# A change to a kernel

A Trainium2 kernel in raw Bass. Each change is traced through the code before it is run; then its result is given, and at the end why.

## The inputs

From the reference program:

~~~python
kernel_name = 'mk_cond_seq_d1_seqx_r8_fb9be7'
~~~

The reference program's inputs, by name, type and shape:

~~~text
x: float32 [32, 128, 144]
cond_1152: float32 [32, 144]
L0_cond_Wq: float32 [144, 144]
L0_cond_Wk: float32 [144, 144]
L0_cond_Wv: float32 [144, 144]
L0_cond_Wp: float32 [144, 144]
L0_cond_bp: float32 [144]
L0_cond_W1: float32 [144, 576]
L0_cond_b1: float32 [576]
L0_cond_W2: float32 [576, 144]
L0_cond_b2: float32 [144]
L0_cond_Wa: float32 [144, 864]
L0_cond_ba: float32 [864]
~~~

## The kernel

This version passes the check below. Parts that the changes do not touch are left out, as marked.

~~~python
from contextlib import ExitStack
import numpy as np
import concourse.bass as bass
from concourse import mybir
F32 = mybir.dt.float32
F32R = mybir.dt.float32r
BF16 = mybir.dt.bfloat16
ALU = mybir.AluOpType
ACT = mybir.ActivationFunctionType
AX = mybir.AxisListType
NB, T, D = 32, 128, 144
H = 16
HD = D // H
# ... lines 14 to 16 left out
KA = 128
KB = D - KA
HH = H // 2
FC = (FF + 127) // 128
FL = FF - (FC - 1) * 128
MASKED = -3.0e38
# ... lines 23 to 28 stand in the diff
    mod_dram = nc.dram_tensor("modulation", [NB, 6 * D], F32, kind="Internal").ap()
    ctx = ExitStack()
    with ctx:
        def sb(name, shape, dt=F32):
            return ctx.enter_context(nc.sbuf_tensor(name, shape, dt))
        def sem(name):
            return ctx.enter_context(nc.semaphore(name))
        def view(t, offset, dims, parts=128):
            width = int(np.prod(t.shape[1:]))
            return bass.AP(t, offset, [[width, parts], *dims])
        def slot_pair(p, q, k):
            offset, step = slots(q, k)
            return view(stack[p], offset, [[step, 2], [HS, H], [1, HD]])
# ... lines 42 to 48 stand in the diff
        w1_tail = sb("w1_tail", [3 * KB, FF])
# ... lines 50 to 55 left out
        wp_a = sb("wp_a", [128, D])
        wp_b = sb("wp_b", [KB + 1, D])
# ... lines 58 to 78 left out
        bcg = [sb(f"bcg{p}", [128, D]) for p in range(2)]
# ... lines 80 to 82 left out
        y3 = [sb(f"y3{p}", [128, YW], F32R) for p in range(2)]
# ... lines 84 to 94 stand in the diff
        ctxn = sb("ctxn", [128, D + 1])
        backT = sb("backT", [128, 2, 128])
        gated = sb("gated", [128, D])
        hT = [sb(f"hT{p}", [128, FC, 256]) for p in range(2)]
        gated2 = [sb(f"gated2{t}", [128, D]) for t in range(2)]
        bank = [ctx.enter_context(nc.psum_tensor(f"bank{i}", [128, 512], F32)) for i in range(8)]
        B_XT, B_QKV, B_QKT, B_CTX = 0, 1, 2, 7
# ... lines 102 to 108 stand in the diff
            "identities consts vconsts cond_act cond_T condT_ev mod_mm mod_ev weights w1_high w1_split "
# ... lines 110 to 132 stand in the diff
        block = ctx.enter_context(nc.Block())
        @block.sync
        def _(sp):
# ... lines 136 to 140 left out
            sp.dma_start(wa_a[:, :], Wa[0:KA, :]).then_inc(s["wa_in"], 16)
            sp.dma_start(wa_b[0:KB, :], Wa[KA:D, :]).then_inc(s["wa_in"], 16)
            sp.dma_start(wa_b[KB:KB + 1, :], ba.unsqueeze(0)).then_inc(s["wa_in"], 16)
# ... lines 144 to 146 left out
            for n, w in enumerate((Wq, Wk, Wv)):
                sp.dma_start(wqkv[:, n * D:(n + 1) * D], w[0:KA, :]).then_inc(s["wqkv_in"], 16)
# ... lines 149 to 152 left out
            sp.dma_start(wp_a[:, :], Wp[0:KA, :]).then_inc(s["wp_in"], 16)
            sp.dma_start(wp_b[0:KB, :], Wp[KA:D, :]).then_inc(s["wp_in"], 16)
            sp.dma_start(wp_b[KB:KB + 1, :], bp.unsqueeze(0)).then_inc(s["wp_in"], 16)
            sp.wait_ge(s["mod_out0"], 16)
# ... lines 157 to 174 stand in the diff
            load_x(3)
            sp.dma_start(w1[:, :], W1[0:KA, :]).then_inc(s["w1_in"], 16)
            sp.dma_start(w1_tail[:, :], thrice(W1, FF)).then_inc(s["w1_in"], 16)
            sp.dma_start(w2[:, 0:FC - 1, :], W2[0:(FC - 1) * 128, :].rearrange("(c p) d -> p c d", p=128))\
                .then_inc(s["w2_in"], 16)
            sp.dma_start(w2[0:FL, FC - 1, :], W2[(FC - 1) * 128:FF, :]).then_inc(s["w2_in"], 16)
            sp.dma_start(w2[FL:FL + 1, FC - 1, :], b2.unsqueeze(0)).then_inc(s["w2_in"], 16)
            with nc.allow_non_contiguous_dma(reason="the bias of the hidden layer, one element a partition"):
# ... lines 183 to 188 stand in the diff
            def load2(j, t):
                b = 2 * j + t
                if due(b - 1):
                    sp.wait_ge(s["ym2_ready"], b - 1)
                sp.dma_start(bcm[t][:, :], row(b, 3 * D, 2 * D)).then_inc(s[f"bc2_in{t}"], 16)
            def gate2(j, t):
# ... lines 195 to 197 left out
                sp.dma_start(bcg[t][:, :], row(b, 5 * D, D)).then_inc(s[f"bcg_in{t}"], 16)
            sp.wait_ge(s["mod_out1"], 16)
            sp.wait_ge(s["ym_ready"], NB)
# ... lines 201 to 223 left out
            sp.wait_ge(s["out_done"], 16 * NPAIR)
        @block.gpsimd
        def _(pool):
            g = nc.gpsimd
            g.memset(identf[:, :], 0.0)
            g.memset(identb[:, :], 0.0).then_inc(s["identities"], 1)
            pool.wait_ge(s["identities"], 1)
            for m in (identf, identb):
                last = g.affine_select(out=m[:, :], in_=m[:, :], compare_op=ALU.not_equal, fill=1.0, base=0,
# ... lines 233 to 254 stand in the diff
                pool.wait_ge(s[arrived], count)
                pool.wait_ge(s[ready], b + 1)
                g.tensor_tensor(ts[p][:, :], tn[p][:, :], bcm[p][:, D:2 * D], ALU.mult).then_inc(s[scaled], 1)
                pool.wait_ge(s[scaled], b + 1)
                g.tensor_tensor(ym[p][:, :], ts[p][:, :], bcm[p][:, 0:D], ALU.add).then_inc(s[ym_ready], 1)
                pool.wait_ge(s[ym_ready], b + 1)
                if due(used_count):
                    pool.wait_ge(s[used], used_count)
                standing()
                g.tensor_scalar(y3[p][:, 0:D], ym[p][:, :], 1.0, 0.0, ALU.mult, ALU.add).then_inc(s[yhi], 1)
                g.tensor_scalar(y3[p][:, Y_HI_B:Y_HI_B + KB], ym[p][:, KA:D], 1.0, 0.0, ALU.mult, ALU.add)
                pool.wait_ge(s[yhi], b + 1)
                g.tensor_tensor(y3[p][:, Y_LO_B:Y_LO_B + KB], ym[p][:, KA:D], y3[p][:, KA:D].bitcast(F32),
# ... lines 268 to 279 stand in the diff
                mid = slot_pair(p, 2, 2)
                g.tensor_scalar(mid, r, 1.0, 0.0, ALU.mult, ALU.add).then_inc(s["mid_ready"], 1)
# ... lines 282 to 289 stand in the diff
                                base=0, pattern=[[0, HH], [1, 128]], channel_multiplier=-1)\
                    .then_inc(s["p_ready"], 1)
            def split_w1():
# ... lines 293 to 300 left out
                g.tensor_tensor(w1_rest[2 * KB:3 * KB, :], w1_tail[2 * KB:3 * KB, :],
                                w1_rest[2 * KB:3 * KB, :].bitcast(F32), ALU.subtract)\
                    .then_inc(s["w1_split"], 1)
                pool.wait_ge(s["w1_split"], 1)
# ... lines 305 to 329 stand in the diff
        def _(act):
# ... lines 331 to 339 left out
            a.copy(condT[0:KB + 1, 1, :], bank[0][0:KB + 1, NB:2 * NB]).then_inc(s["condT_ev"], 1)
            deviation(1, 0, XG)
            for n in range(2):
                dst = mod[:, n * 3 * D:(n + 1) * 3 * D].rearrange("p (n d) -> p n d", n=3)
                src = bank[1 + n][0:NB, 0:3 * D].rearrange("p (n d) -> p n d", n=3)
# ... lines 345 to 375 stand in the diff
                        act.wait_ge(s["pv_done"], 2 * b + h - 1)
# ... lines 377 to 417 stand in the diff
                    n = 128 if c < FC - 1 else FL
                    act.wait_ge(s["w1_done"], FC * j + c + 1)
                    if c == 0:
                        if due(2 * j - 2):
                            act.wait_ge(s["w2_done"], 2 * j - 2)
# ... lines 423 to 431 stand in the diff
            with act.Fori(1, NPAIR // 2) as k:
# ... lines 433 to 435 left out
        def _(dve):
            v = nc.vector
            v.memset(cond_silu[:, D:D + 1], 1.0)
# ... lines 439 to 445 stand in the diff
                for b in range(n * XG, (n + 1) * XG):
                    last = v.bn_stats(st1[:, b, :], xr[:, b, :])
                last.then_inc(s["stats"], 1)
# ... lines 449 to 460 left out
            def inverse_deviation(times, lo, hi):
                g = slice(lo, hi)
                base = 4 * (times - 1)
# ... lines 464 to 469 left out
                dve.wait_ge(s["nchain"], base + 3)
                v.reciprocal(rstd[:, g], rsd[:, g]).then_inc(s["nchain"], 1)
                dve.wait_ge(s["nchain"], base + 4)
                v.tensor_scalar(rstd[:, g], rstd[:, g], 2.0, None, ALU.mult).then_inc(s["norm_ready"], 1)
                dve.wait_ge(s["norm_ready"], 2 * times - 1)
                v.scalar_tensor_tensor(out=nmr[:, g], in0=mean_sum[:, g], scalar=-0.5, in1=rstd[:, g],
                                       op0=ALU.mult, op1=ALU.mult).then_inc(s["norm_ready"], 1)
                dve.wait_ge(s["norm_ready"], 2 * times)
            def normalize(b, p, name, used):
                if due(b - 1):
                    dve.wait_ge(s[used], b - 1)
# ... lines 481 to 488 stand in the diff
                hi = slot_pair(p, 0, 0)
# ... lines 490 to 545 stand in the diff
            dve.wait_ge(s["stats"], 1)
# ... lines 547 to 555 left out
            v.tensor_tensor(wqkv_rest[2 * KB:3 * KB, :], wqkv_tail[2 * KB:3 * KB, :],
                            wqkv_rest[2 * KB:3 * KB, :].bitcast(F32), ALU.subtract).then_inc(s["weights"], 1)
# ... lines 558 to 571 left out
            def evacuate_y2(j, q):
                for t in range(2):
                    b = 2 * j + t
                    dve.wait_ge(s["xT2_done"], b + 1)
                    if t == 0:
                        if due(FC * j - FC):
                            dve.wait_ge(s["w1_done"], FC * j - FC)
                    v.tensor_copy(yT[q][:, 0:2, t * 128:(t + 1) * 128],
# ... lines 580 to 618 stand in the diff
                for t in range(2):
                    b = 2 * j + t
                    dve.wait_ge(s["w2_done"], b + 1)
                    dve.wait_ge(s[f"bcg_in{t}"], 16 * (NPAIR + 1) + 16 * j)
# ... lines 623 to 646 left out
        def _(pe):
            mmul = nc.tensor.matmul
            tr = nc.tensor.transpose
# ... lines 650 to 653 left out
            tr(bank[0][0:KB + 1, NB:2 * NB], cond_silu[:, KA:D + 1], identf[0:NB, 0:NB]).then_inc(s["cond_T"], 1)
            pe.wait_ge(s["condT_ev"], 1)
            pe.wait_ge(s["wa_in"], 48)
            for n in range(2):
                cols = slice(n * 3 * D, (n + 1) * 3 * D)
                mmul(bank[1 + n][0:NB, 0:3 * D], condT[:, 0, :], wa_a[:, cols], start=True, stop=False)
                mmul(bank[1 + n][0:NB, 0:3 * D], condT[0:KB + 1, 1, :], wa_b[:, cols],
                     start=False, stop=True).then_inc(s["mod_mm"], 1)
            def transpose_y(dst, src):
# ... lines 663 to 674 stand in the diff
                dst = bank[B_QKV][:, 0:3 * D]
                mmul(dst, yT[p][:, 0, 0:128], wqkv_hi[:, :], start=True, stop=False)
                mmul(dst, yT[p][:, 0, 0:128], wqkv_lo[:, :], start=False, stop=False)
# ... lines 678 to 685 stand in the diff
                    if due(b):
                        pe.wait_ge(s["kTev"], b)
                else:
                    pe.wait_ge(s["qTev"], b + 1)
                dst = bank[B_QKT][:, :].bitcast(BF16)
                for j in range(HH):
# ... lines 692 to 702 stand in the diff
                    last_max = 4 * b + 2 * h + n - 1
                    if due(last_max):
                        pe.wait_ge(s["max_done"], last_max)
                    mmul(bank[k][:, :].rearrange("p (h t) -> p h t", t=128), identb[:, :],
                         mask[:, :].unsqueeze(1).to_broadcast([128, HH // 2, 128]),
# ... lines 708 to 773 stand in the diff
            front_x(0, 1)
            pe.wait_ge(s["weights"], 2)
            pe.wait_ge(s["mod_ev"], 4)
# ... lines 777 to 811 stand in the diff
                    if due(b - 1):
                        pe.wait_ge(s["yT2_ready"], b - 1)
                    transpose_y(bank[t], y3[t]).then_inc(s["xT2_done"], 1)
            def expand(j, q, chunks):
                pe.wait_ge(s["yT2_ready"], 2 * j + 2)
                for c in chunks:
                    n = 128 if c < FC - 1 else FL
                    f = slice(c * 128, c * 128 + n)
                    dst = bank[H_BANK[c]][0:n, 0:256]
                    before = FC * j + c - 2 if c >= 3 else FC * (j - 1) + (FC - 1, FC, 3)[c]
                    if due(before):
                        pe.wait_ge(s["silu_done"], before)
                    mmul(dst, w1_hi[:, f], yT[q][:, 0, :], start=True, stop=False)
                    mmul(dst, w1_hi[:, f], yT[q][:, 1, :], start=False, stop=False)
                    mmul(dst, w1_lo[:, f], yT[q][:, 0, :], start=False, stop=False)
                    mmul(dst, w1_rest[:, f], yT[q][0:3 * KB, 2, :], start=False, stop=True)\
                        .then_inc(s["w1_done"], 1)
            def contract(j, q):
                for t in range(2):
# ... lines 831 to 833 left out
                    for c in range(FC):
# ... lines 835 to 837 left out
                        last = mmul(bank[5 + t][:, 0:D], hT[q][0:n, c, t * 128:(t + 1) * 128], w2[0:n, c, :],
                                    start=(c == 0), stop=(c == FC - 1))
                    last.then_inc(s["w2_done"], 1)
            def pair(j, q, front):
                expand(j, q, range(FC))
                if front:
# ... lines 844 to 864 stand in the diff
                pair(2 * k + 1, 1, True)
# ... lines 866 to 884 left out
~~~

## The check

Each version is built for the chip and then run in the instruction-level simulator with its race detector on. The run must end, and the outputs must be finite and agree with the reference within bounds. A version can fail by a data race, a semaphore race, a deadlock, NaN or inf, wrong values, a read of memory that it has not written, or a refusal by the build. The simulator fills memory that was never written with NaN and refuses most reads of bytes that still belong to an earlier tile.

## Change 1, to the kernel above

~~~diff
--- before.py
+++ after.py
@@ -23,6 +23,7 @@
 Y_LO_B, Y_HI_B, Y_LO_A = D, D + KB, D + 2 * KB
 YW = D + 2 * KB + KA
 HS = 64
+M_ROW = 6 * HD
 def slots(q, k):
     return q * HD, H * HS + (k - q) * HD
 def build(nc, x, cond, Wq, Wk, Wv, Wp, bp, W1, b1, W2, b2, Wa, ba, out):
@@ -42,7 +43,6 @@
         identf = sb("identf", [128, 128])
         identb = sb("identb", [128, 128], BF16)
         mask = sb("mask", [128, 128], BF16)
-        pick = sb("pick", [128, HH, 128], BF16)
         wqkv = sb("wqkv", [128, 3 * D])
         wqkv_tail = sb("wqkv_tail", [3 * KB, 3 * D])
         w1 = sb("w1", [128, FF])
@@ -84,11 +84,11 @@
         yT = [sb(f"yT{p}", [128, 3, 256], F32R) for p in range(2)]
         stack = [sb(f"stack{p}", [128, 2 * H * HS], BF16) for p in range(2)]
         resid = [sb(f"resid{p}", [128, 2 * D]) for p in range(2)]
-        vx = [sb(f"vx{p}", [128, H, HD + 1]) for p in range(2)]
-        qkT = [sb(f"qkT{p}", [128, 2, HH, 128], BF16) for p in range(2)]
+        vx = [sb(f"vx{u}", [128, H, HD + 1]) for u in range(4)]
+        qkT = [sb(f"qkT{u}", [128, 2, HH, 128], BF16) for u in range(4)]
         mx = sb("mx", [128, 2, HH])
-        mm = [sb(f"mm{h}", [128, 128], BF16) for h in range(2)]
-        mT = [sb(f"mT{h}", [128, 128], BF16) for h in range(2)]
+        mm = [sb(f"mm{h}", [128, 2, 2, HH // 2], BF16) for h in range(2)]
+        mT = [sb(f"mT{h}", [2 * HH, 128], BF16) for h in range(2)]
         P = [sb(f"P{h}", [128, HH, 128]) for h in range(2)]
         ctxT = sb("ctxT", [128, 4, 128])
         rden = sb("rden", [128, H])
@@ -102,7 +102,7 @@
         S_BANK = (3, 4)
         ST_BANK = (5, 6)
         H_BANK = (2, 3, 4, 2, 3)
-        m_slot = (bank[B_XT][:, 384:448].bitcast(BF16), bank[B_QKV][:, 448:512].bitcast(BF16))
+        m_slot = (bank[B_XT][0:2 * HH, 384:448].bitcast(BF16), bank[B_QKV][0:2 * HH, 448:512].bitcast(BF16))
         s = {n: sem(n) for n in (
             "x_in0 x_in1 x_in2 x_in3 cond_in wa_in wqkv_in w1_in wp_in w2_in b1_in "
             "mod_out0 mod_out1 bcm_in0 bcm_in1 bcg_in0 bcg_in1 out_done "
@@ -110,23 +110,23 @@
             "stats moments ve_ready sd_ready nchain norm_ready "
             "t_ready scaled ym_ready yhi_ready y_ready xT_done yT_ready qkv_done qk_high v_ready resid_ready "
             "mid_ready stack_ready dup_ready qT_done kT_done qTev kTev "
-            "s_done max_done mhi mm_ready mT_done mT_ev st_done exp_done p_ready pv_done "
+            "s_done max_done mhi mm_ready mT_done mT_ev m_placed0 m_placed1 st_done exp_done p_ready pv_done "
             "ctxT_ev tok_done rden_ready ctxn_ready back_done back_ev wp_done gated_read x1_ready stats2 "
             "bc2_in0 bc2_in1 t2_ready scaled2 ym2_ready yhi2_ready y2_ready xT2_done yT2_ready w1_done silu_done w2_done "
             "gated2_ready result_ready").split()}
         def due(count):
             return not (isinstance(count, int) and count <= 0)
-        def later(i, p, d):
-            return i + (p + d) // 2, (p + d) % 2
+        def later(i, u, d):
+            return i + (u + d) // 4, (u + d) % 4
         def sequences(eng, step):
-            step(0, 0, False, 3)
-            step(0, 1, True, 3)
-            step(1, 0, True, 3)
-            with eng.Fori(1, (NB - 4) // 2) as i:
-                step(i, 1, True, 3)
-                step(i + 1, 0, True, 3)
-            for b in range(NB - 3, NB):
-                step(b // 2, b % 2, True, NB - 1 - b)
+            for b in range(4):
+                step(0, b, min(b, 2), 3)
+            with eng.Fori(1, NB // 4 - 1) as i:
+                for u in range(4):
+                    step(i, u, 2, 3)
+            for b in range(NB - 4, NB + 1):
+                step(b // 4, b % 4, 2, NB - 1 - b)
+        LAST = (NB // 4 - 1, 3)
         XG = NB // 4
         NEARLY = NB - 4
         NPAIR = NB // 2
@@ -157,18 +157,33 @@
             def row(b, lo, n):
                 return mod_dram[bass.ds(b, 1), lo:lo + n].to_broadcast([128, n]) if not isinstance(b, int) \
                     else mod_dram[b:b + 1, lo:lo + n].to_broadcast([128, n])
-            def load_modulation(i, p):
-                b = 2 * i + p
+            def load_modulation(i, u):
+                b, p = 4 * i + u, u % 2
                 if due(b - 1):
                     sp.wait_ge(s["ym_ready"], b - 1)
                 sp.dma_start(bcm[p][:, :], row(b, 0, 2 * D)).then_inc(s[f"bcm_in{p}"], 16)
-            def step(i, p, tail, more):
-                b = 2 * i + p
-                if more >= 2:
-                    load_modulation(*later(i, p, 2))
+            def load_gate(i, u):
+                b, p = 4 * i + u, u % 2
                 if due(b - 1):
                     sp.wait_ge(s["gated_read"], b - 1)
                 sp.dma_start(bcg[p][:, :], row(b, 2 * D, D)).then_inc(s[f"bcg_in{p}"], 16)
+            def place_maxima(i, u, h):
+                b = 4 * i + u
+                sp.wait_ge(s["mT_ev"], 2 * b + h + 1)
+                for n in range(2):
+                    for w in range(2):
+                        r = 64 * n + M_ROW + w
+                        c = (2 * n + w) * HH // 2
+                        sp.dma_start(qkT[u][r:r + 1, 0, h * HH // 2:(h + 1) * HH // 2, :],
+                                     mT[h][c:c + HH // 2, :]).then_inc(s[f"m_placed{h}"], 16)
+            def step(i, u, behind, more):
+                if behind >= 1:
+                    load_gate(*later(i, u, -1))
+                if more >= 0:
+                    place_maxima(i, u, 0)
+                    place_maxima(i, u, 1)
+                if more >= 3:
+                    load_modulation(*later(i, u, 3))
             load_modulation(0, 0)
             load_modulation(0, 1)
             load_x(2)
@@ -183,6 +198,7 @@
                 sp.dma_start(b1c[:, 0:FC - 1], b1[0:(FC - 1) * 128].rearrange("(c p) -> p c", p=128))\
                     .then_inc(s["b1_in"], 16)
                 sp.dma_start(b1c[0:FL, FC - 1:FC], b1[(FC - 1) * 128:FF].unsqueeze(1)).then_inc(s["b1_in"], 16)
+            load_modulation(0, 2)
             sp.wait_ge(s["mod_ev"], 4)
             sp.dma_start(mod_dram[:, 3 * D:6 * D], mod[:, 3 * D:6 * D]).then_inc(s["mod_out1"], 16)
             sequences(sp, step)
@@ -233,22 +249,13 @@
                                        pattern=[[-1, 128]], channel_multiplier=1)
             last.then_inc(s["identities"], 1)
             g.memset(mask[:, :], 0.0)
-            g.memset(pick[:, :, :], 0.0)
-            g.memset(mm[0][:, :], 0.0)
-            g.memset(mm[1][:, :], 0.0)
             g.memset(ctxn[:, D:D + 1], 1.0)
-            g.memset(vx[0][:, :, :], 1.0)
-            g.memset(vx[1][:, :, :], 1.0).then_inc(s["consts"], 1)
+            for u in range(4):
+                last = g.memset(vx[u][:, :, :], 1.0)
+            last.then_inc(s["consts"], 1)
             pool.wait_ge(s["consts"], 1)
             g.affine_select(out=mask[:, :], in_=mask[:, :], compare_op=ALU.is_ge, fill=MASKED, base=0,
-                            pattern=[[-1, 128]], channel_multiplier=1)
-            g.affine_select(out=pick[:, :, :], in_=pick[:, :, :], compare_op=ALU.not_equal, fill=-1.0,
-                            base=0, pattern=[[-1, HH], [0, 128]], channel_multiplier=1)\
-                .then_inc(s["consts"], 1)
-            pool.wait_ge(s["consts"], 2)
-            g.affine_select(out=pick[:, :, :], in_=pick[:, :, :], compare_op=ALU.not_equal, fill=-1.0,
-                            base=-HH, pattern=[[-1, HH], [0, 128]], channel_multiplier=1)\
-                .then_inc(s["consts"], 1)
+                            pattern=[[-1, 128]], channel_multiplier=1).then_inc(s["consts"], 1)
             def standing():
                 pool.nop(nofuse=True)
             def modulate(b, p, ready, arrived, count, scaled, ym_ready, yhi, y_ready, used, used_count):
@@ -268,12 +275,12 @@
                                 ALU.subtract)
                 g.tensor_tensor(y3[p][:, Y_LO_A:YW], ym[p][:, 0:KA], y3[p][:, 0:KA].bitcast(F32), ALU.subtract)\
                     .then_inc(s[y_ready], 1)
-            def modulate1(i, p):
-                b = 2 * i + p
-                modulate(b, p, "t_ready", f"bcm_in{p}", 16 * i + 16, "scaled", "ym_ready", "yhi_ready", "y_ready",
+            def modulate1(i, u):
+                b, p = 4 * i + u, u % 2
+                modulate(b, p, "t_ready", f"bcm_in{p}", 16 * (2 * i + u // 2) + 16, "scaled", "ym_ready", "yhi_ready", "y_ready",
                          "xT_done", b - 1)
-            def split(i, p):
-                b = 2 * i + p
+            def split(i, u):
+                b, p = 4 * i + u, u % 2
                 pool.wait_ge(s["resid_ready"], b + 1)
                 standing()
                 r = view(resid[p], 0, [[D, 2], [HD, H], [1, HD]])
@@ -282,8 +289,8 @@
                 g.tensor_scalar(slot_pair(p, 3, 1), r, 1.0, 0.0, ALU.mult, ALU.add)
                 pool.wait_ge(s["mid_ready"], b + 1)
                 g.tensor_tensor(slot_pair(p, 5, 4), r, mid, ALU.subtract).then_inc(s["stack_ready"], 1)
-            def select(i, p, h):
-                b = 2 * i + p
+            def select(i, u, h):
+                b, p = 4 * i + u, u % 2
                 pool.wait_ge(s["exp_done"], 4 * b + 2 * h + 2)
                 standing()
                 g.affine_select(out=P[h][:, :, :], in_=P[h][:, :, :], compare_op=ALU.is_ge, fill=0.0,
@@ -305,25 +312,25 @@
             modulate1(0, 0)
             modulate1(0, 1)
             split(0, 0)
-            def step(i, p, tail, more):
-                if tail:
-                    select(*later(i, p, -1), 1)
-                if more >= 2:
-                    modulate1(*later(i, p, 2))
-                if not tail:
+            modulate1(0, 2)
+            def step(i, u, behind, more):
+                if more >= 1:
+                    split(*later(i, u, 1))
+                if behind >= 1:
+                    select(*later(i, u, -1), 0)
+                    select(*later(i, u, -1), 1)
+                else:
                     split_w1()
-                if more >= 1:
-                    split(*later(i, p, 1))
-                else:
+                if more >= 3:
+                    modulate1(*later(i, u, 3))
+                if more == 0:
                     modulate2(0)
-                select(i, p, 0)
             def modulate2(j):
                 for t in range(2):
                     b = 2 * j + t
                     modulate(b, t, "t2_ready", f"bc2_in{t}", 16 * j + 16, "scaled2", "ym2_ready", "yhi2_ready",
                              "y2_ready", "xT2_done", b - 1)
             sequences(pool, step)
-            select(NPAIR - 1, 1, 1)
             with pool.Fori(1, NPAIR) as j:
                 modulate2(j)
         @block.scalar
@@ -345,31 +352,31 @@
                 act.wait_ge(s["mod_mm"], n + 1)
                 a.copy(dst[:, 0:3:2, :], src[:, 0:3:2, :]).then_inc(s["mod_ev"], 1)
                 a.add(dst[:, 1, :], src[:, 1, :], 1.0).then_inc(s["mod_ev"], 1)
-            def evacuate_y(i, p):
-                b = 2 * i + p
+            def evacuate_y(i, u):
+                b, p = 4 * i + u, u % 2
                 act.wait_ge(s["xT_done"], b + 1)
                 a.copy(yT[p][:, 0:2, 0:128], bank[B_XT][:, 0:256].rearrange("p (c t) -> p c t", c=2))
                 a.copy(yT[p][0:3 * KB, 2, 0:128], bank[B_XT][0:3 * KB, 256:384]).then_inc(s["yT_ready"], 1)
-            def evacuate_qkv(i, p):
-                b = 2 * i + p
+            def evacuate_qkv(i, u):
+                b, p = 4 * i + u, u % 2
                 act.wait_ge(s["qkv_done"], b + 1)
                 if due(b - 1):
                     act.wait_ge(s["kT_done"], b - 1)
                 a.copy(slot_pair(p, 0, 0),
                        bank[B_QKV][:, 0:2 * D].rearrange("p (w h d) -> p w h d", w=2, h=H))\
                     .then_inc(s["qk_high"], 1)
-                if due(2 * b - 2):
-                    act.wait_ge(s["pv_done"], 2 * b - 2)
-                a.copy(vx[p][:, :, 0:HD], bank[B_QKV][:, 2 * D:3 * D].rearrange("p (h d) -> p h d", h=H))\
+                if due(2 * b - 6):
+                    act.wait_ge(s["pv_done"], 2 * b - 6)
+                a.copy(vx[u][:, :, 0:HD], bank[B_QKV][:, 2 * D:3 * D].rearrange("p (h d) -> p h d", h=H))\
                     .then_inc(s["v_ready"], 1)
-            def evacuate_mT(i, p, h):
-                b = 2 * i + p
+            def evacuate_mT(i, u, h):
+                b, p = 4 * i + u, u % 2
                 act.wait_ge(s["mT_done"], 2 * b + h + 1)
-                if due(4 * b + 2 * h - 2):
-                    act.wait_ge(s["st_done"], 4 * b + 2 * h - 2)
+                if due(64 * b):
+                    act.wait_ge(s[f"m_placed{h}"], 64 * b)
                 a.copy(mT[h][:, :], m_slot[h]).then_inc(s["mT_ev"], 1)
-            def exponentials(i, p, h, n):
-                b = 2 * i + p
+            def exponentials(i, u, h, n):
+                b, p = 4 * i + u, u % 2
                 act.wait_ge(s["st_done"], 4 * b + 2 * h + n + 1)
                 if n == 0:
                     if due(2 * b + h - 1):
@@ -377,41 +384,45 @@
                 a.activation(P[h][:, n * HH // 2:(n + 1) * HH // 2, :],
                              bank[ST_BANK[n]][:, :].rearrange("p (h t) -> p h t", t=128), ACT.Exp,
                              scale=SCALE).then_inc(s["exp_done"], 1)
-            def evacuate_ctx(i, p):
-                b = 2 * i + p
+            def evacuate_ctx(i, u):
+                b, p = 4 * i + u, u % 2
                 act.wait_ge(s["pv_done"], 2 * b + 2)
                 if due(b):
                     act.wait_ge(s["tok_done"], b)
                 a.copy(ctxT[:, :, :], bank[B_CTX][:, :].rearrange("p (g t) -> p g t", t=128))\
                     .then_inc(s["ctxT_ev"], 1)
-            def evacuate_back(i, p):
-                b = 2 * i + p
+            def evacuate_back(i, u):
+                b, p = 4 * i + u, u % 2
                 act.wait_ge(s["back_done"], b + 1)
                 if due(b):
                     act.wait_ge(s["wp_done"], b)
-                a.copy(backT[:, 0, :], bank[B_XT][:, 0:128])
-                a.copy(backT[0:KB + 1, 1, :], bank[B_XT][0:KB + 1, 128:256]).then_inc(s["back_ev"], 1)
+                a.copy(backT[:, 0, :], bank[B_CTX][:, 0:128])
+                a.copy(backT[0:KB + 1, 1, :], bank[B_CTX][0:KB + 1, 128:256]).then_inc(s["back_ev"], 1)
             evacuate_y(0, 0)
             evacuate_y(0, 1)
             evacuate_qkv(0, 0)
             deviation(2, XG, NB)
-            def step(i, p, tail, more):
-                if tail and more == 1:
+            def step(i, u, behind, more):
+                if more == 1:
                     deviation(3, 0, NEARLY)
                 if more >= 1:
-                    evacuate_qkv(*later(i, p, 1))
-                if tail:
-                    evacuate_ctx(*later(i, p, -1))
-                evacuate_mT(i, p, 0)
-                exponentials(i, p, 0, 0)
+                    evacuate_qkv(*later(i, u, 1))
+                if behind >= 2:
+                    evacuate_ctx(*later(i, u, -2))
+                if behind >= 1:
+                    exponentials(*later(i, u, -1), 0, 0)
+                    exponentials(*later(i, u, -1), 0, 1)
+                if behind >= 2:
+                    evacuate_back(*later(i, u, -2))
+                if more >= 0:
+                    evacuate_mT(i, u, 0)
+                if behind >= 1:
+                    exponentials(*later(i, u, -1), 1, 0)
+                    exponentials(*later(i, u, -1), 1, 1)
                 if more >= 2:
-                    evacuate_y(*later(i, p, 2))
-                evacuate_mT(i, p, 1)
-                exponentials(i, p, 0, 1)
-                if tail:
-                    evacuate_back(*later(i, p, -1))
-                exponentials(i, p, 1, 0)
-                exponentials(i, p, 1, 1)
+                    evacuate_y(*later(i, u, 2))
+                if more >= 0:
+                    evacuate_mT(i, u, 1)
             sequences(act, step)
             def hidden(j, q, chunks):
                 for c in chunks:
@@ -423,9 +434,9 @@
                     a.activation(hT[q][0:n, c, :], bank[H_BANK[c]][0:n, 0:256], ACT.Silu,
                                  bias=b1c[0:n, c:c + 1]).then_inc(s["silu_done"], 1)
             act.wait_ge(s["b1_in"], 32)
-            evacuate_ctx(NPAIR - 1, 1)
+            evacuate_ctx(*LAST)
             hidden(0, 0, (0,))
-            evacuate_back(NPAIR - 1, 1)
+            evacuate_back(*LAST)
             hidden(0, 0, range(1, FC))
             deviation(4, NEARLY, NB)
             hidden(1, 1, range(FC))
@@ -439,7 +450,8 @@
             for q in range(2):
                 v.memset(hT[q][FL:FL + 1, FC - 1, :], 1.0)
             for p in range(2):
-                v.memset(view(stack[p], 6 * HD, [[HS, 2 * H], [1, HS - 6 * HD]]), 0.0)
+                v.memset(view(stack[p], M_ROW, [[HS, H], [1, HS - M_ROW]]), 0.0)
+                v.memset(view(stack[p], H * HS + M_ROW, [[HS, H], [1, HS - M_ROW]]), -1.0)
             v.memset(bank[B_CTX][:, :], 0.0).then_inc(s["vconsts"], 1)
             def first_statistics(n):
                 dve.wait_ge(s[f"x_in{n}"], 16)
@@ -481,8 +493,8 @@
                 v.tensor_scalar(tn[p][:, :], xr[:, b, :] if isinstance(b, int) else xr[:, bass.ds(b, 1), :],
                                 rstd[:, bass.ds(b, 1)], nmr[:, bass.ds(b, 1)], ALU.mult, ALU.add)\
                     .then_inc(s[name], 1)
-            def residuals(i, p):
-                b = 2 * i + p
+            def residuals(i, u):
+                b, p = 4 * i + u, u % 2
                 dve.wait_ge(s["v_ready"], b + 1)
                 if due(b - 1):
                     dve.wait_ge(s["stack_ready"], b - 1)
@@ -490,56 +502,65 @@
                 v.tensor_tensor(resid[p][:, :].rearrange("p (w h d) -> p w h d", w=2, h=H),
                                 bank[B_QKV][:, 0:2 * D].rearrange("p (w h d) -> p w h d", w=2, h=H),
                                 hi, ALU.subtract).then_inc(s["resid_ready"], 1)
-            def copies(i, p):
-                dve.wait_ge(s["qk_high"], 2 * i + p + 1)
+            def copies(i, u):
+                b, p = 4 * i + u, u % 2
+                dve.wait_ge(s["qk_high"], b + 1)
                 hi = slot_pair(p, 0, 0)
                 v.tensor_copy(slot_pair(p, 1, 3), hi)
                 v.tensor_copy(slot_pair(p, 4, 5), hi).then_inc(s["dup_ready"], 1)
-            def maxima(i, p, h):
-                b = 2 * i + p
+            def maxima(i, u, h):
+                b, p = 4 * i + u, u % 2
                 for n, k in enumerate(S_BANK):
                     dve.wait_ge(s["s_done"], 4 * b + 2 * h + n + 1)
                     v.tensor_reduce(mx[:, h, n * HH // 2:(n + 1) * HH // 2],
                                     bank[k][:, :].rearrange("p (h t) -> p h t", t=128), AX.X, ALU.max)\
                         .then_inc(s["max_done"], 1)
+            def maxima_high(i, u, h):
+                b, p = 4 * i + u, u % 2
                 dve.wait_ge(s["max_done"], 4 * b + 2 * h + 2)
                 if due(2 * b + h - 1):
                     dve.wait_ge(s["mT_done"], 2 * b + h - 1)
-                v.tensor_copy(mm[h][:, 0:HH], mx[:, h, :]).then_inc(s["mhi"], 1)
+                v.tensor_copy(mm[h][:, :, 0, :], mx[:, h, :].rearrange("p (n c) -> p n c", n=2))\
+                    .then_inc(s["mhi"], 1)
+            def maxima_low(i, u, h):
+                b, p = 4 * i + u, u % 2
                 dve.wait_ge(s["mhi"], 2 * b + h + 1)
-                v.tensor_tensor(mm[h][:, HH:2 * HH], mx[:, h, :], mm[h][:, 0:HH], ALU.subtract)\
-                    .then_inc(s["mm_ready"], 1)
-            def evacuate_T(i, p, w):
-                b = 2 * i + p
+                v.tensor_tensor(mm[h][:, :, 1, :], mx[:, h, :].rearrange("p (n c) -> p n c", n=2),
+                                mm[h][:, :, 0, :], ALU.subtract).then_inc(s["mm_ready"], 1)
+            def evacuate_T(i, u, w):
+                b, p = 4 * i + u, u % 2
                 dve.wait_ge(s[("qT_done", "kT_done")[w]], b + 1)
-                if due(4 * b - 4):
-                    dve.wait_ge(s["st_done"], 4 * b - 4)
-                v.tensor_copy(qkT[p][:, w, :, :], bank[B_QKT][:, :].bitcast(BF16)
+                if due(4 * b - 12):
+                    dve.wait_ge(s["st_done"], 4 * b - 12)
+                v.tensor_copy(qkT[u][:, w, :, :], bank[B_QKT][:, :].bitcast(BF16)
                               .rearrange("p (j t) -> p j t", t=128)).then_inc(s[("qTev", "kTev")[w]], 1)
-            def divide(i, p):
-                b = 2 * i + p
+            def invert_sums(i, u):
+                b, p = 4 * i + u, u % 2
                 tok = bank[B_CTX][:, :].rearrange("p (h c) -> p h c", c=32)
                 dve.wait_ge(s["tok_done"], b + 1)
                 v.reciprocal(rden[:, :], tok[:, :, HD]).then_inc(s["rden_ready"], 1)
+            def divide(i, u):
+                b, p = 4 * i + u, u % 2
+                tok = bank[B_CTX][:, :].rearrange("p (h c) -> p h c", c=32)
                 dve.wait_ge(s["rden_ready"], b + 1)
                 if due(b):
                     dve.wait_ge(s["back_done"], b)
                 v.tensor_tensor(ctxn[:, 0:D].rearrange("p (h d) -> p h d", d=HD), tok[:, :, 0:HD],
                                 rden[:, :].unsqueeze(2).to_broadcast([128, H, HD]), ALU.mult)\
                     .then_inc(s["ctxn_ready"], 1)
-            def gate_attention(i, p):
-                b = 2 * i + p
+            def gate_attention(i, u):
+                b, p = 4 * i + u, u % 2
                 dve.wait_ge(s["wp_done"], b + 1)
-                dve.wait_ge(s[f"bcg_in{p}"], 16 * i + 16)
-                v.tensor_tensor(gated[:, :], bank[B_XT][:, 0:D], bcg[p][:, :], ALU.mult)\
+                dve.wait_ge(s[f"bcg_in{p}"], 16 * (2 * i + u // 2) + 16)
+                v.tensor_tensor(gated[:, :], bank[B_CTX][:, 0:D], bcg[p][:, :], ALU.mult)\
                     .then_inc(s["gated_read"], 1)
-            def add_attention(i, p):
-                b = 2 * i + p
+            def add_attention(i, u):
+                b, p = 4 * i + u, u % 2
                 dve.wait_ge(s["gated_read"], b + 1)
                 row = xr[:, bass.ds(b, 1), :]
                 v.tensor_tensor(row, row, gated[:, :].unsqueeze(1), ALU.add).then_inc(s["x1_ready"], 1)
-            def statistics(i, p):
-                b = 2 * i + p
+            def statistics(i, u):
+                b, p = 4 * i + u, u % 2
                 dve.wait_ge(s["x1_ready"], b + 1)
                 v.bn_stats(st2[:, bass.ds(b, 1), :], xr[:, bass.ds(b, 1), :]).then_inc(s["stats2"], 1)
             first_statistics(0)
@@ -580,39 +601,53 @@
                                   bank[t][:, 0:256].rearrange("p (c t) -> p c t", c=2))
                     v.tensor_copy(yT[q][0:3 * KB, 2, t * 128:(t + 1) * 128], bank[t][0:3 * KB, 256:384])\
                         .then_inc(s["yT2_ready"], 1)
-            def step(i, p, tail, more):
-                maxima(i, p, 0)
+            def step(i, u, behind, more):
                 if more >= 1:
-                    copies(*later(i, p, 1))
-                    residuals(*later(i, p, 1))
-                maxima(i, p, 1)
-                if tail:
-                    divide(*later(i, p, -1))
+                    copies(*later(i, u, 1))
+                    residuals(*later(i, u, 1))
+                if more >= 0:
+                    maxima(i, u, 0)
+                    maxima_high(i, u, 0)
+                if behind >= 2:
+                    invert_sums(*later(i, u, -2))
+                if more >= 0:
+                    maxima_low(i, u, 0)
+                if behind >= 2:
+                    divide(*later(i, u, -2))
+                if more >= 3:
+                    ib, ub = later(i, u, 3)
+                    normalize(4 * ib + ub, ub % 2, "t_ready", "scaled")
                 if more == 1:
                     inverse_deviation(3, 0, NEARLY)
+                if more >= 0:
+                    maxima(i, u, 1)
+                    maxima_high(i, u, 1)
+                if behind >= 2:
+                    gate_attention(*later(i, u, -2))
+                if more >= 0:
+                    maxima_low(i, u, 1)
                 if more >= 1:
-                    evacuate_T(*later(i, p, 1), 0)
-                    evacuate_T(*later(i, p, 1), 1)
-                if tail:
-                    gate_attention(*later(i, p, -1))
-                    add_attention(*later(i, p, -1))
-                if more >= 3:
-                    ia, pa = later(i, p, 3)
-                    normalize(2 * ia + pa, pa, "t_ready", "scaled")
-                if tail:
-                    statistics(*later(i, p, -1))
+                    evacuate_T(*later(i, u, 1), 0)
+                if more < 0:
+                    evacuate_y2(0, 0)
+                if behind >= 2:
+                    add_attention(*later(i, u, -2))
+                if more >= 1:
+                    evacuate_T(*later(i, u, 1), 1)
+                if behind >= 2:
+                    statistics(*later(i, u, -2))
                 if more == 2:
                     dve.wait_ge(s["stats2"], NEARLY)
                     moments(3, st2, 0, NEARLY)
                 if more == 1:
                     normalize2(0)
             sequences(dve, step)
-            evacuate_y2(0, 0)
             normalize2(1)
-            divide(NPAIR - 1, 1)
-            gate_attention(NPAIR - 1, 1)
-            add_attention(NPAIR - 1, 1)
-            statistics(NPAIR - 1, 1)
+            invert_sums(*LAST)
+            divide(*LAST)
+            gate_attention(*LAST)
+            add_attention(*LAST)
+            statistics(*LAST)
             dve.wait_ge(s["stats2"], NB)
             moments(4, st2, NEARLY, NB)
             def add_mlp(j):
@@ -663,12 +698,12 @@
                 tr(dst[:, 0:128], src[:, 0:KA].bitcast(F32), identf[:, :])
                 tr(dst[:, 128:256], src[:, Y_LO_A:YW].bitcast(F32), identf[:, :])
                 return tr(dst[0:3 * KB, 256:384], src[:, KA:KA + 3 * KB].bitcast(F32), identf[:, :])
-            def front_x(i, p):
-                b = 2 * i + p
+            def front_x(i, u):
+                b, p = 4 * i + u, u % 2
                 pe.wait_ge(s["y_ready"], b + 1)
                 transpose_y(bank[B_XT], y3[p]).then_inc(s["xT_done"], 1)
-            def front_qkv(i, p):
-                b = 2 * i + p
+            def front_qkv(i, u):
+                b, p = 4 * i + u, u % 2
                 pe.wait_ge(s["yT_ready"], b + 1)
                 if due(2 * b - 2):
                     pe.wait_ge(s["mT_ev"], 2 * b - 2)
@@ -678,8 +713,8 @@
                 mmul(dst, yT[p][:, 1, 0:128], wqkv_hi[:, :], start=False, stop=False)
                 mmul(dst, yT[p][0:3 * KB, 2, 0:128], wqkv_rest[:, :], start=False, stop=True)\
                     .then_inc(s["qkv_done"], 1)
-            def front_T(i, p, w):
-                b = 2 * i + p
+            def front_T(i, u, w):
+                b, p = 4 * i + u, u % 2
                 if w == 0:
                     pe.wait_ge(s["stack_ready"], b + 1)
                     pe.wait_ge(s["dup_ready"], b + 1)
@@ -692,11 +727,11 @@
                     src = stack[p][:, (w * H + 2 * j) * HS:(w * H + 2 * j + 2) * HS]
                     last = tr(dst[:, j * 128:(j + 1) * 128], src, identb[:, :])
                 last.then_inc(s[("qT_done", "kT_done")[w]], 1)
-            def operand(p, w, head):
+            def operand(u, w, head, rows):
                 r = 64 * (head % 2)
-                return qkT[p][r:r + 64, w, head // 2, :]
-            def scores_by_query(i, p, h):
-                b = 2 * i + p
+                return qkT[u][r:r + rows, w, head // 2, :]
+            def scores_by_query(i, u, h):
+                b, p = 4 * i + u, u % 2
                 if h == 0:
                     pe.wait_ge(s["kTev"], b + 1)
                 for n, k in enumerate(S_BANK):
@@ -708,66 +743,60 @@
                          start=True, stop=False, skip_group_check=True)
                     for c in range(HH // 2):
                         head = h * HH + 2 * c + n
-                        last = mmul(bank[k][:, c * 128:(c + 1) * 128], operand(p, 0, head), operand(p, 1, head),
+                        last = mmul(bank[k][:, c * 128:(c + 1) * 128], operand(u, 0, head, M_ROW), operand(u, 1, head, M_ROW),
                                     start=False, stop=True, skip_group_check=True)
                     last.then_inc(s["s_done"], 1)
-            def transpose_m(i, p, h, front):
-                b = 2 * i + p
+            def transpose_m(i, u, h, front):
+                b, p = 4 * i + u, u % 2
                 pe.wait_ge(s["mm_ready"], 2 * b + h + 1)
                 if h == 0:
-                    if due(b - 1):
-                        pe.wait_ge(s["gated_read"], b - 1)
+                    pe.wait_ge(s["yT_ready"], b + 2 if front else NB)
                 elif front:
                     pe.wait_ge(s["resid_ready"], b + 2)
                     pe.wait_ge(s["v_ready"], b + 2)
-                tr(m_slot[h], mm[h][:, :], identb[:, :]).then_inc(s["mT_done"], 1)
-            def scores_by_key(i, p, h, n):
-                b = 2 * i + p
+                tr(m_slot[h], mm[h][:, :, :, :].rearrange("p n w c -> p (n w c)"), identb[:, :]).then_inc(s["mT_done"], 1)
+            def scores_by_key(i, u, h, n):
+                b, p = 4 * i + u, u % 2
                 k = ST_BANK[n]
                 if n == 0:
-                    pe.wait_ge(s["mT_ev"], 2 * b + h + 1)
+                    pe.wait_ge(s[f"m_placed{h}"], 64 * b + 64)
                 last_exp = 4 * b + 2 * h + n - 1
                 if due(last_exp):
                     pe.wait_ge(s["exp_done"], last_exp)
                 for c in range(HH // 2):
-                    mmul(bank[k][:, c * 128:(c + 1) * 128], pick[:, n * HH // 2 + c, :], mT[h][:, :],
-                         start=(c == 0), stop=False, skip_group_check=True)
-                for c in range(HH // 2):
                     head = h * HH + 2 * c + n
-                    last = mmul(bank[k][:, c * 128:(c + 1) * 128], operand(p, 1, head), operand(p, 0, head),
-                                start=False, stop=True, skip_group_check=True)
+                    last = mmul(bank[k][:, c * 128:(c + 1) * 128], operand(u, 1, head, M_ROW + 2),
+                                operand(u, 0, head, M_ROW + 2), start=True, stop=True)
                 last.then_inc(s["st_done"], 1)
-            def weigh(i, p, h):
-                b = 2 * i + p
+            def weigh(i, u, h):
+                b, p = 4 * i + u, u % 2
                 pe.wait_ge(s["p_ready"], 2 * b + h + 1)
                 if h == 0:
                     if due(b):
-                        pe.wait_ge(s["ctxn_ready"], b)
+                        pe.wait_ge(s["gated_read"], b)
                 for g in range(2):
                     for q in range(4):
                         head = h * HH + 4 * g + q
                         slot = (head % 2) * (HH // 2) + (head % HH) // 2
                         last = mmul(bank[B_CTX][32 * q:32 * q + HD + 1, (2 * h + g) * 128:(2 * h + g + 1) * 128],
-                                    vx[p][:, head, :], P[h][:, slot, :], start=True, stop=True)
+                                    vx[u][:, head, :], P[h][:, slot, :], start=True, stop=True)
                 last.then_inc(s["pv_done"], 1)
-            def context_by_token(i, p):
-                b = 2 * i + p
+            def context_by_token(i, u):
+                b, p = 4 * i + u, u % 2
                 pe.wait_ge(s["ctxT_ev"], b + 1)
                 for g in range(4):
                     last = tr(bank[B_CTX][:, g * 128:(g + 1) * 128], ctxT[:, g, :], identf[:, :])
                 last.then_inc(s["tok_done"], 1)
-            def context_back(i, p, more):
-                b = 2 * i + p
+            def context_back(i, u):
+                b, p = 4 * i + u, u % 2
                 pe.wait_ge(s["ctxn_ready"], b + 1)
-                if more >= 2:
-                    pe.wait_ge(s["yT_ready"], b + 4)
-                tr(bank[B_XT][:, 0:128], ctxn[:, 0:KA], identf[:, :])
-                tr(bank[B_XT][0:KB + 1, 128:256], ctxn[:, KA:D + 1], identf[:, :]).then_inc(s["back_done"], 1)
-            def project(i, p):
-                b = 2 * i + p
+                tr(bank[B_CTX][:, 0:128], ctxn[:, 0:KA], identf[:, :])
+                tr(bank[B_CTX][0:KB + 1, 128:256], ctxn[:, KA:D + 1], identf[:, :]).then_inc(s["back_done"], 1)
+            def project(i, u):
+                b, p = 4 * i + u, u % 2
                 pe.wait_ge(s["back_ev"], b + 1)
-                mmul(bank[B_XT][:, 0:D], backT[:, 0, :], wp_a[:, :], start=True, stop=False)
-                mmul(bank[B_XT][:, 0:D], backT[0:KB + 1, 1, :], wp_b[:, :], start=False, stop=True)\
+                mmul(bank[B_CTX][:, 0:D], backT[:, 0, :], wp_a[:, :], start=True, stop=False)
+                mmul(bank[B_CTX][:, 0:D], backT[0:KB + 1, 1, :], wp_b[:, :], start=False, stop=True)\
                     .then_inc(s["wp_done"], 1)
             front_x(0, 0)
             pe.wait_ge(s["yT_ready"], 1)
@@ -777,35 +806,58 @@
             front_qkv(0, 0)
             front_T(0, 0, 0)
             front_T(0, 0, 1)
-            pe.wait_ge(s["consts"], 3)
+            pe.wait_ge(s["resid_ready"], 1)
+            pe.wait_ge(s["v_ready"], 1)
+            front_qkv(0, 1)
+            pe.wait_ge(s["consts"], 2)
             pe.wait_ge(s["wp_in"], 48)
-            def step(i, p, tail, more):
-                scores_by_query(i, p, 0)
+            def step(i, u, behind, more):
+                one, two = later(i, u, -1), later(i, u, -2)
+                if more >= 0:
+                    scores_by_query(i, u, 0)
+                if behind >= 1:
+                    scores_by_key(*one, 0, 0)
+                if behind >= 2:
+                    context_by_token(*two)
+                if behind >= 1:
+                    scores_by_key(*one, 0, 1)
+                if more >= 0:
+                    scores_by_query(i, u, 1)
+                if behind >= 1:
+                    scores_by_key(*one, 1, 0)
+                if behind >= 2:
+                    context_back(*two)
+                if behind >= 1:
+                    scores_by_key(*one, 1, 1)
+                if more >= 0:
+                    transpose_m(i, u, 0, more >= 1)
                 if more >= 1:
-                    front_qkv(*later(i, p, 1))
-                if tail:
-                    weigh(*later(i, p, -1), 1)
-                scores_by_query(i, p, 1)
-                transpose_m(i, p, 0, False)
-                if tail:
-                    context_by_token(*later(i, p, -1))
-                scores_by_key(i, p, 0, 0)
+                    front_T(*later(i, u, 1), 0)
+                if more < 0:
+                    front_x2(0)
+                if behind >= 2:
+                    project(*two)
                 if more >= 2:
-                    front_x(*later(i, p, 2))
-                scores_by_key(i, p, 0, 1)
-                transpose_m(i, p, 1, more >= 1)
+                    front_x(*later(i, u, 2))
+                if more >= 0:
+                    transpose_m(i, u, 1, more >= 1)
+                if more < 0:
+                    expand(0, 0, (0,))
+                if behind >= 1:
+                    weigh(*one, 0)
                 if more >= 1:
-                    front_T(*later(i, p, 1), 0)
-                if tail:
-                    context_back(*later(i, p, -1), more)
-                scores_by_key(i, p, 1, 0)
-                scores_by_key(i, p, 1, 1)
-                if more >= 1:
-                    front_T(*later(i, p, 1), 1)
-                if tail:
-                    project(*later(i, p, -1))
-                weigh(i, p, 0)
+                    front_T(*later(i, u, 1), 1)
+                if more >= 2:
+                    front_qkv(*later(i, u, 2))
+                if more < 0:
+                    expand(0, 0, (1, 2))
+                if behind >= 1:
+                    weigh(*one, 1)
             def front_x2(j):
+                if isinstance(j, int) and j == 0:
+                    pe.wait_ge(s["mT_ev"], 2 * NB)
+                    pe.wait_ge(s["w1_split"], 1)
+                    pe.wait_ge(s["w2_in"], 48)
                 for t in range(2):
                     b = 2 * j + t
                     pe.wait_ge(s["y2_ready"], b + 1)
@@ -844,21 +896,11 @@
                     front_x2(j + 1)
                 contract(j, q)
             sequences(pe, step)
-            last = (NPAIR - 1, 1)
-            pe.wait_ge(s["w1_split"], 1)
-            pe.wait_ge(s["w2_in"], 48)
-            pe.wait_ge(s["mT_ev"], 2 * NB)
-            pe.wait_ge(s["gated_read"], NB - 1)
-            front_x2(0)
-            weigh(*last, 1)
-            expand(0, 0, (0,))
-            context_by_token(*last)
-            expand(0, 0, (1,))
-            context_back(*last, 0)
-            expand(0, 0, (2,))
-            project(*last)
-            expand(0, 0, (3, 4))
-            pe.wait_ge(s["gated_read"], NB)
+            context_by_token(*LAST)
+            expand(0, 0, (3,))
+            context_back(*LAST)
+            expand(0, 0, (4,))
+            project(*LAST)
             front_x2(1)
             contract(0, 0)
             with pe.Fori(0, (NPAIR - 2) // 2) as k:
~~~

### Trace

1. The diff in order.
- `M_ROW = 54`; `pick` goes; `vx` and `qkT` get four slots; `mm` becomes [128,2,2,4], `mT` [16,128], and `m_slot` covers partitions 0:16 of banks 0 and 1.
- New semaphores are `m_placed0/1`; `later` and `sequences` work modulo 4, with a trailing b=32.
- SP gains `load_gate` and `place_maxima`, four DMAs per half into `qkT` rows 54, 55, 118, 119. Pool loses the `pick` setup and is reordered.
- ACT moves exponentials to b-1 and ctx/back to b-2. DVE splits maxima and divide, and writes -1 in the key pad rows.
- PE drops the pick matmuls, reads 56 rows in `scores_by_key`, moves back/project to bank 7, and reorders the step and the tail.

2. Trips. Prologue b=0..3 has behind 0,1,2,2. The Fori has i=1..6, b=4..27. The tail b=28..32 has more 3,2,1,0,-1. At b=32, `one`=31 and `two`=30; `LAST`=31 finishes its context after the loop. Each sequence is covered once.

3. Is the layout of the maxima right? `mm` column is 8n+4w+c, so `mT` row is 8n+4w+c. `c = (2 * n + w) * HH // 2` gives 0,4,8,12. The destination row 64n+54+w, pairs 4h..4h+3, matches head 8h+2c+n, whose `head // 2` is 4h+c and parity n. Query rows 54 and 55 hold high and low; key rows hold -1 from the memset. The 56-row product subtracts the maximum. `scores_by_query` reads only 54 rows, so placement does not disturb it. The values agree.

4. Are the placement counts sound? Each half adds 4*16=64 per sequence. `scores_by_key` waits 64b+64, the full total issued by then, because the next placement needs a later `mT_ev`. The ACT copy into `mT[h]` waits 64b, all earlier reads. At b=0 no wait is needed; at b=31 it is 1984. The Trainium skill page on DMA says that only the full increments mean landed data, and both waits use full totals.

5. Are the four-slot buffers reused too early? `evacuate_T(b)` waits `st_done` 4b-12, which is all four of b-4. For b=4 that is 4. `vx[u]` waits `pv_done` 2b-6, both halves of b-4; for b=4 that is 2. Both close. `mm[h]` waits `mT_done` 2b+h-1, the previous transpose of that half.

6. Does bank 7 hold together? `context_by_token` waits for ACT's `ctxT_ev`; `context_back` waits for DVE's `ctxn_ready`; `project` waits `back_ev`; `weigh(one, 0)` at step b waits `gated_read` b-1, the gate read of b-2. Every engine change is ordered. At LAST, bank 7 follows the same chain with no further weigh.

7. Can the tail stall? In PE step 32, `front_x2(0)` needs `y2_ready` from Pool's `modulate2(0)` at step 31, whose rows SP loads after its sequences. SP's last `load_gate(31)` needs `gated_read` 30, produced by DVE in step 31. PE then projects 30, DVE gates 30, then runs `evacuate_y2(0, 0)`, which releases `expand(0, 0, (0,))`. Chunk 3 waits the first silu, after ACT's `evacuate_ctx(*LAST)`, whose `pv_done` 64 is already issued. No cycle appears.

8. Is bank 1 safe? `transpose_m` with h=1 waits `resid_ready` b+2 and `v_ready` b+2, ending both readers of sequence b+1. `front_qkv(b+2)` then waits `mT_ev` 2(b+2)-2=2b+2, both copies of b. PE writes are kept off bank 1 during ACT's `m_slot[1]` read, although columns 0:432 and 448:512 are disjoint.

9. Is bank 0 equally safe? `m_slot[0]` is columns 384:448, partitions 0:16; `front_x` writes columns 0:384 of the same bank, all partitions. Into the transpose, `pe.wait_ge(s["yT_ready"], b + 2 if front else NB)` ends ACT's read of sequence b+1. The other direction is ACT's `a.copy(mT[h][:, :], m_slot[h])` for h=0 against the following `front_x(b+2)`. Formerly `scores_by_key(i, p, 0, 0)` stood between them and waited `mT_ev` 2b+1. Its wait is now on `m_placed`, and the call for b has moved to step b+1.

10. Does another wait order that pair? PE after `transpose_m(b, 0)` runs `front_T(b+1, 0)`: `stack_ready` b+2, `dup_ready` b+2, `kTev` b+1, all from work not dependent on `evacuate_mT(b, 0)`. `project(b-2)` waits `back_ev` b-1, which ACT issues before `evacuate_mT(b, 0)`. `front_x(b+2)` waits `y_ready` b+3, made by Pool in step b-1 (for b=0, in the prologue). None carries `mT_ev` 2b+1.

11. Numbers. At b=0: transpose into bank 0, `front_T(1, 0)`, no project, then `front_x(2)` waiting only `y_ready` 3; ACT's copy would raise `mT_ev` to 1, which PE first requires as `mT_ev` 2 in `front_qkv(2)`, later. At b=10: `front_x(12)` needs `y_ready` 13, while the copy raises `mT_ev` to 21; PE waits for 22 only at `front_qkv(12)`. At b=29 it is the same with `front_x(31)`; b=30 and 31 have no `front_x`, and `front_x2(0)` waits `mT_ev` 64.

12. Do different columns rescue it? The Trainium skill's PSUM page says that TensorE writing and ScalarE reading one bank and quadrant at once collide even at disjoint columns. Partitions 0:16 are in quadrant 0, which `front_x` writes.

13. Remaining places. `bcg` and `bcm` parity counts use 2i+u//2, right for b=4i+u. The placement DMA pairs [4,128] with [1,4,128], equal at 512 elements; whether the builder objects is not shown. SBUF growth is about 7 KiB.

14. The layout, DMA counts, slots and tail close. The fault expected is the unordered bank-0 pair, ACT reading `m_slot[0]` while PE may run `front_x(b+2)`, present from the first step. The forecast is a data race of the PSUM bank kind; the remaining doubt is how strictly the detector treats disjoint columns.

Verdict before the run: it fails with a data race (chance of passing: 30 in 100).

### Result

The version failed with a data race.

~~~text
PsumBankConflict: PSUM bank conflict (core 0): Activation READ(bank0) and the earlier PE WRITE(bank0) both use PSUM bank 0, partitions 0-31, and nothing orders them: the earlier instruction is PE instruction #68 and engine Activation is only synchronized with PE instructions through #57.
Prior Instruction I-2751 :  PE Matmult out=[dt.float32@bank0_set+256:[[512, 48], [1, 128]]] in=[dt.float32@identf_set:[[128, 128], [1, 128]], dt.float32@y30_set+128:[[304, 128], [1, 48]]] start_tensor_calc=True stop_tensor_calc=True is_transpose=True tile_size=(128, 64) tile_position=(0, 0)  update:S[xT_done]++1
Current Instruction I-937 : ACT TensorCopy wait:S[mT_done]>=1 out=[dt.bfloat16@mT0_set:[[128, 16], [1, 128]]] in=[dt.bfloat16@bank0_set+768:[[1024, 16], [1, 128]]]  update:S[mT_ev]++1
~~~

## Trying a fix

Steps 9 to 11 found this fault. ACT's mT[0] copy, which raises `mT_ev`, reads bank 0 at offset 768 in bfloat16 (`m_slot[0]`), while the last transpose of `front_x`, PE #68, writes there at +256. Activation is synchronized with PE only through #57. A wait in `front_x` must supply the missing order.

~~~diff
--- before.py
+++ after.py
@@ -702,4 +702,6 @@
                 b, p = 4 * i + u, u % 2
                 pe.wait_ge(s["y_ready"], b + 1)
+                if due(2 * b - 3):
+                    pe.wait_ge(s["mT_ev"], 2 * b - 3)
                 transpose_y(bank[B_XT], y3[p]).then_inc(s["xT_done"], 1)
             def front_qkv(i, u):
~~~

`front_x(b+2)` now waits for `mT_ev` 2b+1, exactly the h=0 copy of sequence b. The first two calls need no wait. The new risk is a stall, but before that copy ACT needs only PE work already issued and the placements of b-1; `evacuate_y` comes after it. Bank 1 already has its wait. What remains is a second fault hidden in the reordered loop or tail, since the run stopped very early. Chance of passing: 80 in 100.

The patched version passed the check.

The run confirms the patched version in build and simulator; it was not run on a chip. The patch cures the fault: `2 * b - 3` is the least count that includes the h=0 copy two sequences earlier. It gives up the overlap of `front_x(b+2)` with that copy. From b=2 on, `project(b-2)` already waits for the ACT work queued ahead of the copy, through `back_ev` b-1. The call for b+2 stays in its new place, and the printed code shows no other place to mend.

## Why change 1 failed

The Trainium skill's PSUM page gives the deciding rule: TensorE writing and ScalarE reading one bank and quadrant must be ordered, even at disjoint columns. It reports an error and wrong reads on the chip, so an actual overlap would do harm (not run). Before the change, the `mT_ev` wait of 2b+1 in `scores_by_key(i, p, 0, 0)`, ahead of `front_x`, also covered this ACT read.

The trace in hindsight. The forecast was right, and steps 9 to 11 decided it. Step 9 is false where it says `front_x` writes "columns 0:384 of the same bank, all partitions": columns 256:384 are written only on partitions 0:48; the quadrant 0 overlap stands. Steps 10 to 12 hold. The result settles step 14's doubt, since the checker counts disjoint columns as a conflict. The patched version passed with the same placement DMAs, so step 13's doubt about their [4,128] to [1,4,128] shapes is settled for build and simulator.

To carry over. When software pipelining moves a call or changes the semaphore it waits on, list which PSUM reads and writes of other engines its old wait also covered, and check that the next access to that bank and quadrant by a different engine is still ordered after them, by that wait or by another, whatever columns it uses.
